# A change to a kernel

A Trainium2 kernel in Tile. Each change is traced through the code before it is run; then its result is given, and at the end why.

## The inputs

From the reference program:

~~~python
kernel_name = 'mk_flamingo_gated_d1_seqx_r4_4e5f4d'
~~~

The reference program's inputs, by name, type and shape:

~~~text
x: float32 [8, 256, 512]
ctx_2048: float32 [8, 256, 512]
mask_BxS2_bk0: bool [8, 256]
g_xattn: float32 [1]
g_ffn: float32 [1]
L0_ffn_w_router: float32 [8, 512]
L0_ffn_w_gate: float32 [8, 192, 512]
L0_ffn_w_up: float32 [8, 192, 512]
L0_ffn_w_down: float32 [8, 512, 192]
~~~

## The kernel

This version passes the check below.

~~~python
import math
from contextlib import ExitStack
import concourse.bass as bass
import concourse.tile as tile
from concourse import mybir
from concourse.masks import make_identity
from concourse._compat import with_exitstack
FP = mybir.dt.float32
I32 = mybir.dt.int32
U32 = mybir.dt.uint32
AF = mybir.ActivationFunctionType
ALU = mybir.AluOpType
AX = mybir.AxisListType
PSUM = bass.MemoryType.PSUM
DRAM = bass.MemoryType.DRAM
PE, DVE, ACT, POOL, SP = (getattr(mybir.EngineType, n) for n in ("PE", "DVE", "Activation", "Pool", "SP"))
P = 128
B, S, D, M = 8, 256, 512, 256
E, I = 8, 192
T = B * S
TT = S // P
NT = T // P
HC = D // P
MC = M // P
IH = I // 2
NQ = 2 * NT + E - 1
EPS = 1e-5
SC = 1.0 / math.sqrt(D)
BIG = 1e30
@with_exitstack
def gated_xattn_moe(ctx: ExitStack, tc: tile.TileContext, x, ctxn, ctxT, mask, g_x, g_f, wr, wgu, wd, out):
    nc = tc.nc
    const = ctx.enter_context(tc.tile_pool(name="const", bufs=1))
    wp = ctx.enter_context(tc.tile_pool(name="w", bufs=1))
    xp = ctx.enter_context(tc.tile_pool(name="x", bufs=NT))
    cp = ctx.enter_context(tc.tile_pool(name="ctx", bufs=3))
    wk = ctx.enter_context(tc.tile_pool(name="work", bufs=1))
    sm_ = ctx.enter_context(tc.tile_pool(name="small", bufs=4))
    rt = ctx.enter_context(tc.tile_pool(name="route", bufs=1))
    ps = ctx.enter_context(tc.tile_pool(name="ps", bufs=8, space=PSUM))
    dr = ctx.enter_context(tc.tile_pool(name="dr", bufs=1, space=DRAM))
    def row(shape, name):
        return wk.tile(shape, FP, tag="row", bufs=10, name=name)
    def half(shape, name):
        return wk.tile(shape, FP, tag="half", bufs=8, name=name)
    def bank(shape, name):
        return ps.tile(shape, FP, tag="ps", name=name)
    ident = const.tile([P, P], FP, name="ident")
    make_identity(nc, ident)
    ones = const.tile([P, P], FP, name="ones")
    nc.gpsimd.memset(ones, 1.0)
    below = const.tile([P, P], FP, name="below")
    nc.gpsimd.affine_select(out=below, in_=ones, pattern=[[1, P]], compare_op=ALU.is_gt, fill=0.0,
                            base=0, channel_multiplier=-1)
    col = const.tile([P, P], FP, name="col")
    nc.gpsimd.iota(col, pattern=[[1, P]], base=0, channel_multiplier=0, allow_small_or_imprecise_dtypes=True)
    tok = const.tile([P, NT], FP, name="tok")
    nc.gpsimd.iota(tok, pattern=[[P, NT]], base=0, channel_multiplier=1, allow_small_or_imprecise_dtypes=True)
    cnt = const.tile([P, NT], FP, name="cnt")
    nc.gpsimd.iota(cnt, pattern=[[P, NT]], base=0, channel_multiplier=0, allow_small_or_imprecise_dtypes=True)
    keep = const.tile([P, E, NT], FP, name="keep")
    nc.gpsimd.memset(keep, 1.0)
    nc.gpsimd.memset(keep[:, :, 0:1], 0.0)
    mhalf = const.tile([P, 1], FP, name="mhalf")
    nc.gpsimd.memset(mhalf, -0.5)
    xs, cs = [], []
    for b in range(B):
        for t in range(TT):
            xt = xp.tile([P, D], FP, tag="xt", name=f"x_{b}_{t}")
            xs.append(xt)
    def load_batch(b):
        for t in range(TT):
            r = b * S + t * P
            nc.sync.dma_start(out=xs[b * TT + t], in_=x[r:r + P, :])
        mk = cp.tile([P, M], mask.dtype, tag="mk", name=f"mk_{b}")
        nc.sync.dma_start(out=mk, in_=mask[b:b + 1, :].broadcast_to([P, M]))
        cT = cp.tile([P, HC, M], FP, tag="cT", name=f"cT_{b}")
        nc.sync.dma_start(out=cT, in_=ctxT[b])
        cn = cp.tile([P, MC, D], FP, tag="cn", name=f"cn_{b}")
        nc.sync.dma_start(out=cn, in_=ctxn[b].rearrange("(c p) d -> p c d", p=P))
        cs.append((mk, cT, cn))
    load_batch(0)
    gates = const.tile([P, 2], FP, name="gates")
    nc.sync.dma_start(out=gates[:, 0:1], in_=g_x.unsqueeze(0).broadcast_to([P, 1]))
    nc.sync.dma_start(out=gates[:, 1:2], in_=g_f.unsqueeze(0).broadcast_to([P, 1]))
    tg = const.tile([P, 2], FP, name="tg")
    nc.scalar.activation(tg, gates, AF.Tanh)
    hg = const.tile([P, 1], FP, name="hg")
    nc.vector.tensor_scalar(hg, tg[:, 1:2], 0.5, None, ALU.mult)
    wr_sb = wp.tile([P, HC, E], FP, name="wr_sb")
    nc.sync.dma_start(out=wr_sb, in_=wr)
    load_batch(1)
    load_batch(2)
    wgu_sb = wp.tile([P, HC, E * 2 * I], FP, name="wgu_sb")
    wd_sb = wp.tile([IH, 2, E * D], FP, name="wd_sb")
    def load_expert(e):
        nc.sync.dma_start(out=wgu_sb[:, :, e * 2 * I:(e + 1) * 2 * I], in_=wgu[:, :, e * 2 * I:(e + 1) * 2 * I])
        nc.sync.dma_start(out=wd_sb[:, :, e * D:(e + 1) * D], in_=wd[:, :, e * D:(e + 1) * D])
    xn_d = dr.tile([T, D], FP, name="xn_d")
    y_d = dr.tile([NQ * P, D], FP, name="y_d")
    lg = rt.tile([P, NT, E], FP, name="lg")
    mx = rt.tile([P, NT, 8], FP, name="mx")
    ix = rt.tile([P, NT, 8], U32, name="ix")
    KEEP = {}
    def stats(src, nm):
        st = sm_.tile([P, 6], FP, tag="st", name=f"st_{nm}")
        nc.vector.bn_stats(st, src)
        mv = sm_.tile([P, 2], FP, tag="mv", name=f"mv_{nm}")
        nc.vector.bn_aggr(mv, st)
        rs = sm_.tile([P, 1], FP, tag="rs", name=f"rs_{nm}")
        nc.vector.tensor_scalar(mv[:, 1:2], mv[:, 1:2], EPS, None, ALU.add)
        nc.gpsimd.tensor_tensor(rs, mv[:, 1:2], mhalf, ALU.pow)
        return mv, rs
    def turned(src, nm, n=P):
        pt = bank([P, HC, n], f"pt_{nm}")
        for c in range(HC):
            nc.tensor.transpose(pt[:, c, :], src[:, c * P:(c + 1) * P], ident)
        dst = wk.tile([P, HC, n], FP, tag="xT", bufs=4, name=f"xT_{nm}")
        nc.scalar.copy(dst, pt)
        return dst
    def batch_head(b):
        mk = cs[b][0]
        neg = half([P, M], f"neg_{b}")
        nc.vector.tensor_scalar(neg, mk, -1.0, BIG, ALU.add, ALU.mult)
        vg = sm_.tile([P, 1], FP, tag="vg", name=f"vg_{b}")
        nc.vector.tensor_reduce(vg, mk, AX.X, ALU.max)
        nc.vector.tensor_mul(vg, vg, tg[:, 0:1])
        KEEP["neg", b], KEEP["vg", b] = neg, vg
    def a_stats(i):
        KEEP["mva", i], KEEP["rsa", i] = stats(xs[i], f"a{i}")
    def a_norm(i):
        mv, rs = KEEP.pop(("mva", i)), KEEP.pop(("rsa", i))
        nb = sm_.tile([P, 1], FP, tag="nb", name=f"nb_{i}")
        nc.vector.scalar_tensor_tensor(nb, mv[:, 0:1], -1.0, rs, ALU.mult, ALU.mult)
        y = row([P, D], f"xa_{i}")
        nc.scalar.activation(y, xs[i], AF.Identity, bias=nb, scale=rs)
        KEEP["xa", i] = y
    def a_turn(i):
        KEEP["xaT", i] = turned(KEEP.pop(("xa", i)), f"a{i}")
    def a_scores(i):
        xT, cT = KEEP.pop(("xaT", i)), cs[i // TT][1]
        psc = bank([P, M], f"psc_{i}")
        for c in range(HC):
            nc.tensor.matmul(psc, lhsT=xT[:, c, :], rhs=cT[:, c, :], start=(c == 0), stop=(c == HC - 1))
        sc = half([P, M], f"sc_{i}")
        nmx = sm_.tile([P, 1], FP, tag="nmx", name=f"nmx_{i}")
        nc.vector.tensor_tensor_reduce(sc, psc, KEEP["neg", i // TT], -SC, BIG, ALU.add, ALU.min, nmx)
        pr = half([P, M], f"pr_{i}")
        den = sm_.tile([P, 1], FP, tag="den", name=f"den_{i}")
        nc.scalar.activation(pr, sc, AF.Exp, bias=nmx, scale=-1.0, accum_out=den)
        r = sm_.tile([P, 1], FP, tag="r", name=f"r_{i}")
        KEEP["pr", i], KEEP["r", i], KEEP["den", i] = pr, r, den
    def a_probs(i):
        pr = KEEP.pop(("pr", i))
        ppt = bank([P, MC, P], f"ppt_{i}")
        for c in range(MC):
            nc.tensor.transpose(ppt[:, c, :], pr[:, c * P:(c + 1) * P], ident)
        prT = half([P, MC, P], f"prT_{i}")
        nc.scalar.copy(prT, ppt)
        r, den = KEEP["r", i], KEEP.pop(("den", i))
        nc.vector.reciprocal(r, den)
        nc.vector.tensor_mul(r, r, KEEP["vg", i // TT])
        KEEP["prT", i] = prT
    def a_values(i):
        prT, cn = KEEP.pop(("prT", i)), cs[i // TT][2]
        pav = bank([P, D], f"pav_{i}")
        for c in range(MC):
            nc.tensor.matmul(pav, lhsT=prT[:, c, :], rhs=cn[:, c, :], start=(c == 0), stop=(c == MC - 1))
        nc.vector.scalar_tensor_tensor(xs[i], pav, KEEP.pop(("r", i)), xs[i], ALU.mult, ALU.add)
        KEEP["mvf", i], KEEP["rsf", i] = stats(xs[i], f"f{i}")
    def f_norm(i):
        mv, rs = KEEP.pop(("mvf", i)), KEEP.pop(("rsf", i))
        y = row([P, D], f"xf_{i}")
        nc.vector.tensor_scalar(y, xs[i], mv[:, 0:1], rs, ALU.subtract, ALU.mult)
        nc.gpsimd.dma_start(out=xn_d[i * P:(i + 1) * P, :], in_=y)
        KEEP["xf", i] = y
    def f_turn(i):
        KEEP["xfT", i] = turned(KEEP.pop(("xf", i)), f"f{i}")
    def f_logits(i):
        xT = KEEP.pop(("xfT", i))
        plg = bank([P, E], f"plg_{i}")
        for c in range(HC):
            nc.tensor.matmul(plg, lhsT=xT[:, c, :], rhs=wr_sb[:, c, :], start=(c == 0), stop=(c == HC - 1))
        nc.vector.tensor_copy(lg[:, i, :], plg)
        nc.vector.max(mx[:, i, :], lg[:, i, :])
        nc.vector.max_index(ix[:, i, :], mx[:, i, :], lg[:, i, :])
    def on(f, i):
        if 0 <= i < NT:
            f(i)
    with tc.manual_schedule(engines={PE, DVE, ACT, POOL, SP}):
        a_stats(0)
        batch_head(0)
        a_stats(1)
        a_norm(0)
        for s in range(NT + 5):
            on(a_stats, s + 2)
            on(a_turn, s)
            on(a_norm, s + 1)
            on(f_logits, s - 4)
            on(a_probs, s - 2)
            if s % TT == 0 and 0 < s < NT:
                batch_head(s // TT)
            on(a_scores, s - 1)
            on(a_values, s - 2)
            on(f_turn, s - 3)
            on(f_norm, s - 2)
            if s % TT == 1 and s // TT + 3 < B:
                load_batch(s // TT + 3)
            if 3 <= s < 3 + E:
                load_expert(s - 3)
    K2 = 2 * NT
    ixf = rt.tile([P, NT, 2], FP, name="ixf")
    nc.vector.tensor_copy(ixf, ix[:, :, 0:2])
    ex = rt.tile([P, NT], FP, name="ex")
    nc.vector.tensor_sub(ex, mx[:, :, 1], mx[:, :, 0])
    nc.scalar.activation(ex, ex, AF.Exp)
    w12 = rt.tile([P, 2, NT], FP, name="w12")
    one = rt.tile([P, NT], FP, name="one")
    nc.vector.tensor_scalar(one, ex, 1.0, None, ALU.add)
    nc.vector.reciprocal(one, one)
    nc.vector.tensor_scalar(w12[:, 0, :], one, hg, None, ALU.mult)
    nc.vector.tensor_mul(w12[:, 1, :], ex, w12[:, 0, :])
    m1 = rt.tile([P, E, NT], FP, name="m1")
    m2 = rt.tile([P, E, NT], FP, name="m2")
    both = rt.tile([P, E, NT], FP, name="both")
    ecol = col[:, 0:E].unsqueeze(2).broadcast_to([P, E, NT])
    for m, k in ((m1, 0), (m2, 1)):
        nc.vector.tensor_tensor(m, ecol, ixf[:, :, k].unsqueeze(1).broadcast_to([P, E, NT]), ALU.is_equal)
    nc.vector.tensor_add(both, m1, m2)
    ppx = bank([P, E, NT], "ppx")
    nc.tensor.matmul(ppx, lhsT=below, rhs=both, start=True, stop=True)
    ptt = bank([P, E, NT], "ptt")
    nc.tensor.matmul(ptt, lhsT=ones, rhs=both, start=True, stop=True)
    tot = rt.tile([P, E, NT], FP, name="tot")
    nc.vector.tensor_copy(tot, ptt)
    inc = rt.tile([P, E, NT], FP, name="inc")
    nc.vector.tensor_tensor_scan(inc.rearrange("p e t -> p (e t)"), keep.rearrange("p e t -> p (e t)"),
                                 tot.rearrange("p e t -> p (e t)"), 0.0, ALU.mult, ALU.add)
    rank = rt.tile([P, E, NT], FP, name="rank")
    nc.vector.tensor_sub(rank, inc, tot)
    nc.vector.tensor_add(rank, rank, ppx)
    more = rt.tile([P, E, NT], FP, name="more")
    nc.vector.tensor_tensor(more, inc[:, :, NT - 1:NT].broadcast_to([P, E, NT]),
                            cnt.unsqueeze(1).broadcast_to([P, E, NT]), ALU.is_gt)
    nti = rt.tile([P, E], FP, name="nti")
    nc.vector.tensor_reduce(nti, more, AX.X, ALU.add)
    end = rt.tile([P, E], FP, name="end")
    nc.vector.tensor_tensor_scan(end, ones[:, 0:E], nti, 0.0, ALU.mult, ALU.add)
    base = rt.tile([P, E], FP, name="base")
    nc.vector.tensor_sub(base, end, nti)
    nc.vector.scalar_tensor_tensor(rank, base.unsqueeze(2).broadcast_to([P, E, NT]), float(P), rank, ALU.mult, ALU.add)
    pos = rt.tile([P, 2, NT], FP, name="pos")
    for k, m in enumerate((m1, m2)):
        nc.vector.tensor_mul(m, m, rank)
        nc.vector.tensor_reduce(pos[:, k, :], m.rearrange("p e t -> p t e"), AX.X, ALU.add)
    posi = rt.tile([P, 2, NT], I32, name="posi")
    nc.vector.tensor_copy(posi, pos)
    qr_i = rt.tile([P, 2, K2], I32, name="qr_i")
    flat = posi.rearrange("p k t -> p (k t)")
    nc.vector.tensor_scalar(qr_i[:, 0, :], flat, 7, None, ALU.arith_shift_right)
    nc.vector.tensor_scalar(qr_i[:, 1, :], flat, P - 1, None, ALU.bitwise_and)
    qr = rt.tile([P, 2, K2], FP, name="qr")
    nc.vector.tensor_copy(qr, qr_i)
    later = rt.tile([1, NQ, E - 1], FP, name="later")
    nc.vector.tensor_tensor(later, col[0:1, 0:NQ].unsqueeze(2).broadcast_to([1, NQ, E - 1]),
                            end[0:1, 0:E - 1].unsqueeze(1).broadcast_to([1, NQ, E - 1]), ALU.is_ge)
    eq = rt.tile([1, NQ], FP, name="eq")
    nc.vector.tensor_reduce(eq, later, AX.X, ALU.add)
    eqi = rt.tile([1, NQ], I32, name="eqi")
    nc.vector.tensor_copy(eqi, eq)
    val = rt.tile([P, K2, 2, NQ], FP, name="val")
    at_q = rt.tile([P, K2, NQ], FP, name="at_q")
    nc.vector.tensor_tensor(at_q, col[:, 0:NQ].unsqueeze(1).broadcast_to([P, K2, NQ]),
                            qr[:, 0, :].unsqueeze(2).broadcast_to([P, K2, NQ]), ALU.is_equal)
    for k in range(2):
        nc.vector.tensor_tensor(val[:, k * NT:(k + 1) * NT, 0, :], at_q[:, k * NT:(k + 1) * NT, :],
                                tok.unsqueeze(2).broadcast_to([P, NT, NQ]), ALU.mult)
    nc.vector.tensor_tensor(val[:, :, 1, :], at_q,
                            w12.rearrange("p k t -> p (k t)").unsqueeze(2).broadcast_to([P, K2, NQ]), ALU.mult)
    plist = bank([P, 2 * NQ], "plist")
    CH = 8
    for c in range(K2 // CH):
        at_r = rt.tile([P, CH, P], FP, tag="at_r", bufs=2, name=f"at_r_{c}")
        nc.vector.tensor_tensor(at_r, col.unsqueeze(1).broadcast_to([P, CH, P]),
                                qr[:, 1, c * CH:(c + 1) * CH].unsqueeze(2).broadcast_to([P, CH, P]), ALU.is_equal)
        for j in range(CH):
            k = c * CH + j
            nc.tensor.matmul(plist, lhsT=at_r[:, j, :], rhs=val[:, k].rearrange("p a q -> p (a q)"),
                             start=(k == 0), stop=(k == K2 - 1))
    ids = rt.tile([P, NQ], U32, name="ids")
    nc.vector.tensor_copy(ids, plist[:, 0:NQ])
    wq = rt.tile([P, NQ], FP, name="wq")
    nc.vector.tensor_copy(wq, plist[:, NQ:2 * NQ])
    xgT, gu, hh = {}, {}, {}
    ex_q = {}
    def gather(q):
        xg = row([P, D], f"xg_{q}")
        nc.gpsimd.indirect_dma_start(out=xg, out_offset=None, in_=xn_d[:, :],
                                     in_offset=bass.IndirectOffsetOnAxis(ap=ids[:, q:q + 1], axis=0))
        return xg
    def turn(q):
        xgT[q] = turned(xg[q], f"g{q}")
    def gate_up(q):
        v = nc.values_load(eqi[0:1, q:q + 1], engines=[PE], min_val=0, max_val=E - 1,
                           skip_runtime_bounds_check_because="a sum of seven comparisons")
        ex_q[q] = v
        pgu = bank([P, 2 * I], f"pgu_{q}")
        for c in range(HC):
            nc.tensor.matmul(pgu, lhsT=xgT[q][:, c, :], rhs=wgu_sb[:, c, bass.ds(v * (2 * I), 2 * I)],
                             start=(c == 0), stop=(c == HC - 1))
        th = half([P, I], f"th_{q}")
        nc.scalar.activation(th, pgu[:, 0:I], AF.Tanh, scale=0.5)
        nc.vector.scalar_tensor_tensor(th, th, 1.0, pgu[:, 0:I], ALU.add, ALU.mult)
        h = half([P, I], f"h_{q}")
        nc.vector.tensor_mul(h, th, pgu[:, I:2 * I])
        hh[q] = h
    hTs = {}
    def flip(q):
        pht = bank([IH, 2, P], f"pht_{q}")
        for k in range(2):
            nc.tensor.transpose(pht[:, k, :], hh[q][:, k * IH:(k + 1) * IH], ident)
        hT = half([IH, 2, P], f"hT_{q}")
        nc.vector.tensor_copy(hT, pht)
        hTs[q] = hT
    def down(q):
        hT = hTs[q]
        py = bank([P, D], f"py_{q}")
        for k in range(2):
            nc.tensor.matmul(py, lhsT=hT[:, k, :], rhs=wd_sb[:, k, bass.ds(ex_q[q] * D, D)],
                             start=(k == 0), stop=(k == 1))
        y = row([P, D], f"y_{q}")
        nc.scalar.activation(y, py, AF.Copy, scale=wq[:, q:q + 1])
        nc.sync.dma_start(out=y_d[q * P:(q + 1) * P, :], in_=y)
    AHEAD = 4
    xg = [gather(q) for q in range(AHEAD)]
    with tc.manual_schedule(engines={PE, DVE, ACT, POOL}):
        turn(0)
        turn(1)
        for q in range(NQ + 2):
            if q + AHEAD < NQ:
                xg.append(gather(q + AHEAD))
            if q < NQ:
                gate_up(q)
            if 1 <= q <= NQ:
                flip(q - 1)
            if q + 2 < NQ:
                turn(q + 2)
            if q >= 2:
                down(q - 2)
    for g in range(NT):
        yy = []
        for k in range(2):
            yg = row([P, D], f"yg_{g}_{k}")
            nc.gpsimd.indirect_dma_start(out=yg, out_offset=None, in_=y_d[:, :],
                                         in_offset=bass.IndirectOffsetOnAxis(ap=posi[:, k, g:g + 1].bitcast(U32), axis=0))
            yy.append(yg)
        for yg in yy:
            nc.vector.tensor_add(xs[g], xs[g], yg)
        nc.sync.dma_start(out=out[g * P:(g + 1) * P, :], in_=xs[g])
def kernel(x, ctx_2048, mask_BxS2_bk0, g_xattn, g_ffn, L0_ffn_w_router, L0_ffn_w_gate, L0_ffn_w_up, L0_ffn_w_down):
    import numpy as np
    import concourse.bacc as bacc
    from concourse.bass_utils import run_bass_kernel_spmd
    x, ctxn, mask, g_x, g_f, wr, wg, wu, wd = (np.asarray(a) for a in (
        x, ctx_2048, mask_BxS2_bk0, g_xattn, g_ffn, L0_ffn_w_router, L0_ffn_w_gate, L0_ffn_w_up, L0_ffn_w_down))
    c = np.ascontiguousarray
    wgu = np.concatenate([wg, wu], axis=1)
    arrays = {
        "x": c(x.reshape(T, D)),
        "ctxn": c(ctxn),
        "ctxT": c(ctxn.reshape(B, M, HC, P).transpose(0, 3, 2, 1)),
        "mask": c(mask),
        "g_x": c(g_x),
        "g_f": c(g_f),
        "wr": c(wr.reshape(E, HC, P).transpose(2, 1, 0)),
        "wgu": c(wgu.reshape(E * 2 * I, HC, P).transpose(2, 1, 0)),
        "wd": c(wd.reshape(E, D, 2, IH).transpose(3, 2, 0, 1).reshape(IH, 2, E * D)),
    }
    nc = bacc.Bacc("TRN2", target_bir_lowering=False, num_devices=1)
    args = [nc.dram_tensor(k, a.shape, mybir.dt.from_np(a.dtype), kind="ExternalInput").ap() for k, a in arrays.items()]
    args.append(nc.dram_tensor("out", (T, D), FP, kind="ExternalOutput").ap())
    with tile.TileContext(nc) as tc:
        gated_xattn_moe(tc, *args)
    r = run_bass_kernel_spmd(nc, [arrays], core_ids=[0])
    return r.results[0]["out"].reshape(B, S, D)
~~~

## The check

Each version is built for the chip and then run in the instruction-level simulator with its race detector on. The run must end, and the outputs must be finite and agree with the reference within bounds. A version can fail by a data race, a semaphore race, a deadlock, NaN or inf, wrong values, a read of memory that it has not written, or a refusal by the build. The simulator fills memory that was never written with NaN and refuses most reads of bytes that still belong to an earlier tile. Tile gives a tile its slot at its first write; tiles of one tag take their slots in the order in which the code first writes them, while other ready work may be reordered; a deadlock over slots is found when the kernel is built. The race detector takes semaphore waits and drains, with what follows from them, as order. Queue order serves between TensorE's matmuls and transposes, except in the row-tile case below; on another engine it does not order a compute instruction's write after an earlier compute instruction's read, whatever the distance. It also counts as data races, when nothing orders them, two engines on one PSUM bank and 32-partition quadrant, reads included; two matmuls from different row tiles of one tiling mode into one bank and quadrant; and two Pool instructions in which different Q7 cores both read or both write the same 16 partitions, the cores being counted from each operand's start partition. A wait on an engine's compute instruction covers its earlier compute instructions. Most reads of SBUF or PSUM bytes last written under another tensor's name are refused, padding included.

## Change 1, to the kernel above

~~~diff
--- before.py
+++ after.py
@@ -23,7 +23,13 @@
 HC = D // P
 MC = M // P
 IH = I // 2
-NQ = 2 * NT + E - 1
+EJ = E + 1
+NL = 2 * EJ
+LT = T // P
+NQ = NT + E - 1
+Q2 = 32
+NS = Q2 + NQ
+N0 = NT + 3
 EPS = 1e-5
 SC = 1.0 / math.sqrt(D)
 BIG = 1e30
@@ -49,20 +55,34 @@
     make_identity(nc, ident)
     ones = const.tile([P, P], FP, name="ones")
     nc.gpsimd.memset(ones, 1.0)
+    mhalf = const.tile([P, 1], FP, name="mhalf")
+    nc.gpsimd.memset(mhalf, -0.5)
+    warm = const.tile([P, 1], FP, name="warm")
+    nc.scalar.activation(warm, mhalf, AF.Exp)
     below = const.tile([P, P], FP, name="below")
     nc.gpsimd.affine_select(out=below, in_=ones, pattern=[[1, P]], compare_op=ALU.is_gt, fill=0.0,
                             base=0, channel_multiplier=-1)
-    col = const.tile([P, P], FP, name="col")
-    nc.gpsimd.iota(col, pattern=[[1, P]], base=0, channel_multiplier=0, allow_small_or_imprecise_dtypes=True)
-    tok = const.tile([P, NT], FP, name="tok")
-    nc.gpsimd.iota(tok, pattern=[[P, NT]], base=0, channel_multiplier=1, allow_small_or_imprecise_dtypes=True)
-    cnt = const.tile([P, NT], FP, name="cnt")
-    nc.gpsimd.iota(cnt, pattern=[[P, NT]], base=0, channel_multiplier=0, allow_small_or_imprecise_dtypes=True)
-    keep = const.tile([P, E, NT], FP, name="keep")
+    rest = const.tile([P, P], FP, name="rest")
+    nc.gpsimd.affine_select(out=rest, in_=ones, pattern=[[-1, P]], compare_op=ALU.is_ge, fill=0.0,
+                            base=0, channel_multiplier=1)
+    ecol = const.tile([P, 2, EJ], FP, name="ecol")
+    nc.gpsimd.iota(ecol, pattern=[[0, 2], [1, EJ]], base=0, channel_multiplier=0, allow_small_or_imprecise_dtypes=True)
+    lbase = const.tile([1, NL], FP, name="lbase")
+    nc.gpsimd.iota(lbase, pattern=[[T, NL]], base=0, channel_multiplier=0, allow_small_or_imprecise_dtypes=True)
+    ltile = const.tile([P, NL], FP, name="ltile")
+    nc.gpsimd.iota(ltile, pattern=[[-LT, NL]], base=0, channel_multiplier=0, allow_small_or_imprecise_dtypes=True)
+    nc.gpsimd.tensor_scalar(ltile[:, E:EJ], ltile[:, E:EJ], float(Q2), None, ALU.add)
+    keep = const.tile([P, NL], FP, name="keep")
     nc.gpsimd.memset(keep, 1.0)
-    nc.gpsimd.memset(keep[:, :, 0:1], 0.0)
-    mhalf = const.tile([P, 1], FP, name="mhalf")
-    nc.gpsimd.memset(mhalf, -0.5)
+    nc.gpsimd.memset(keep[:, E:EJ], 0.0)
+    qv = const.tile([P, 1], FP, name="qv")
+    nc.gpsimd.iota(qv, pattern=[[0, 1]], base=0, channel_multiplier=1, allow_small_or_imprecise_dtypes=True)
+    iw = const.tile([P, NT, 2, 2], FP, name="iw")
+    nc.gpsimd.iota(iw[:, :, :, 0], pattern=[[P, NT], [0, 2]], base=0, channel_multiplier=1,
+                   allow_small_or_imprecise_dtypes=True)
+    none = const.tile([P, NL * LT, 2], FP, name="none")
+    nc.gpsimd.memset(none, 0.0)
+    nc.gpsimd.memset(none[:, :, 0:1], float(T))
     xs, cs = [], []
     for b in range(B):
         for t in range(TT):
@@ -84,9 +104,7 @@
     nc.sync.dma_start(out=gates[:, 0:1], in_=g_x.unsqueeze(0).broadcast_to([P, 1]))
     nc.sync.dma_start(out=gates[:, 1:2], in_=g_f.unsqueeze(0).broadcast_to([P, 1]))
     tg = const.tile([P, 2], FP, name="tg")
-    nc.scalar.activation(tg, gates, AF.Tanh)
     hg = const.tile([P, 1], FP, name="hg")
-    nc.vector.tensor_scalar(hg, tg[:, 1:2], 0.5, None, ALU.mult)
     wr_sb = wp.tile([P, HC, E], FP, name="wr_sb")
     nc.sync.dma_start(out=wr_sb, in_=wr)
     load_batch(1)
@@ -96,11 +114,17 @@
     def load_expert(e):
         nc.sync.dma_start(out=wgu_sb[:, :, e * 2 * I:(e + 1) * 2 * I], in_=wgu[:, :, e * 2 * I:(e + 1) * 2 * I])
         nc.sync.dma_start(out=wd_sb[:, :, e * D:(e + 1) * D], in_=wd[:, :, e * D:(e + 1) * D])
-    xn_d = dr.tile([T, D], FP, name="xn_d")
-    y_d = dr.tile([NQ * P, D], FP, name="y_d")
-    lg = rt.tile([P, NT, E], FP, name="lg")
+    xn_d = dr.tile([T + 1, D], FP, name="xn_d")
+    x2_d = dr.tile([T + 1, D], FP, name="x2_d")
+    acc_d = dr.tile([T + 1, D], FP, name="acc_d")
+    list_d = dr.tile([NL * T, 2], FP, name="list_d")
+    nc.gpsimd.dma_start(out=list_d.rearrange("(p r) c -> p r c", p=P), in_=none)
+    for d in (xn_d, x2_d, acc_d):
+        nc.gpsimd.dma_start(out=d[T:T + 1, :], in_=none[0:1].rearrange("p r c -> p (r c)")[:, 0:D])
     mx = rt.tile([P, NT, 8], FP, name="mx")
     ix = rt.tile([P, NT, 8], U32, name="ix")
+    rank = bank([P, NL], "rank")
+    nc.tensor.matmul(rank, lhsT=ones[0:1, :], rhs=lbase, start=True, stop=True)
     KEEP = {}
     def stats(src, nm):
         st = sm_.tile([P, 6], FP, tag="st", name=f"st_{nm}")
@@ -124,7 +148,6 @@
         nc.vector.tensor_scalar(neg, mk, -1.0, BIG, ALU.add, ALU.mult)
         vg = sm_.tile([P, 1], FP, tag="vg", name=f"vg_{b}")
         nc.vector.tensor_reduce(vg, mk, AX.X, ALU.max)
-        nc.vector.tensor_mul(vg, vg, tg[:, 0:1])
         KEEP["neg", b], KEEP["vg", b] = neg, vg
     def a_stats(i):
         KEEP["mva", i], KEEP["rsa", i] = stats(xs[i], f"a{i}")
@@ -159,7 +182,7 @@
         nc.scalar.copy(prT, ppt)
         r, den = KEEP["r", i], KEEP.pop(("den", i))
         nc.vector.reciprocal(r, den)
-        nc.vector.tensor_mul(r, r, KEEP["vg", i // TT])
+        nc.vector.tensor_scalar(r, r, KEEP["vg", i // TT], tg[:, 0:1], ALU.mult, ALU.mult)
         KEEP["prT", i] = prT
     def a_values(i):
         prT, cn = KEEP.pop(("prT", i)), cs[i // TT][2]
@@ -172,7 +195,8 @@
         mv, rs = KEEP.pop(("mvf", i)), KEEP.pop(("rsf", i))
         y = row([P, D], f"xf_{i}")
         nc.vector.tensor_scalar(y, xs[i], mv[:, 0:1], rs, ALU.subtract, ALU.mult)
-        nc.gpsimd.dma_start(out=xn_d[i * P:(i + 1) * P, :], in_=y)
+        nc.sync.dma_start(out=x2_d[i * P:(i + 1) * P, :], in_=xs[i])
+        nc.sync.dma_start(out=xn_d[i * P:(i + 1) * P, :], in_=y)
         KEEP["xf", i] = y
     def f_turn(i):
         KEEP["xfT", i] = turned(KEEP.pop(("xf", i)), f"f{i}")
@@ -181,9 +205,46 @@
         plg = bank([P, E], f"plg_{i}")
         for c in range(HC):
             nc.tensor.matmul(plg, lhsT=xT[:, c, :], rhs=wr_sb[:, c, :], start=(c == 0), stop=(c == HC - 1))
-        nc.vector.tensor_copy(lg[:, i, :], plg)
-        nc.vector.max(mx[:, i, :], lg[:, i, :])
-        nc.vector.max_index(ix[:, i, :], mx[:, i, :], lg[:, i, :])
+        KEEP["plg", i] = plg
+    def f_choose(i):
+        plg = KEEP.pop(("plg", i))
+        nc.vector.max(mx[:, i, :], plg)
+        nc.vector.max_index(ix[:, i, :], mx[:, i, :], plg)
+        m = sm_.tile([P, 2, EJ], FP, tag="m", name=f"m_{i}")
+        nc.vector.tensor_tensor(m, ecol, ix[:, i, 0:2].unsqueeze(2).broadcast_to([P, 2, EJ]), ALU.is_equal)
+        KEEP["m", i] = m
+        if i % TT == TT - 1:
+            weights(i - TT + 1, i + 1)
+    def weights(lo, hi):
+        n = hi - lo
+        d = sm_.tile([P, n], FP, tag="d", name=f"d_{lo}")
+        nc.vector.tensor_sub(d, mx[:, lo:hi, 1], mx[:, lo:hi, 0])
+        nc.scalar.activation(d, d, AF.Exp)
+        o = sm_.tile([P, n], FP, tag="o", name=f"o_{lo}")
+        nc.vector.tensor_scalar(o, d, 1.0, None, ALU.add)
+        nc.vector.reciprocal(o, o)
+        nc.vector.tensor_scalar(iw[:, lo:hi, 0, 1], o, hg, None, ALU.mult)
+        nc.vector.tensor_mul(iw[:, lo:hi, 1, 1], d, iw[:, lo:hi, 0, 1])
+    def f_rank(i):
+        m = KEEP["m", i].rearrange("p k e -> p (k e)")
+        nc.tensor.matmul(rank, lhsT=below, rhs=m, start=False, stop=True)
+        at = sm_.tile([P, 2, EJ], FP, tag="at", name=f"at_{i}")
+        nc.vector.tensor_mul(at, KEEP["m", i], rank.rearrange("p (k e) -> p k e", k=2))
+        pos = sm_.tile([P, 2], U32, tag="pos", name=f"pos_{i}")
+        with nc.allow_low_precision(reason="whole numbers under 2 ** 16"):
+            nc.vector.tensor_reduce(pos, at, AX.X, ALU.add)
+        nc.tensor.matmul(rank, lhsT=rest, rhs=KEEP.pop(("m", i)).rearrange("p k e -> p (k e)"), start=False, stop=True)
+        KEEP["pos", i] = pos
+    def f_list(i):
+        pos = KEEP.pop(("pos", i))
+        for k in range(2):
+            free(nc.gpsimd.indirect_dma_start(
+                out=list_d[:, :], out_offset=bass.IndirectOffsetOnAxis(ap=pos[:, k:k + 1], axis=0),
+                in_=iw[:, i, k, :], in_offset=None), "list")
+    def free(inst, group):
+        inst = inst.ins
+        tc.declare_no_dep(inst, group=group, reason="other rows")
+        tc.add_to_no_dep_group(group, inst)
     def on(f, i):
         if 0 <= i < NT:
             f(i)
@@ -192,171 +253,148 @@
         batch_head(0)
         a_stats(1)
         a_norm(0)
-        for s in range(NT + 5):
+        for s in range(NT + 6):
             on(a_stats, s + 2)
             on(a_turn, s)
             on(a_norm, s + 1)
+            if s == 1:
+                nc.scalar.activation(tg, gates, AF.Tanh)
+                nc.vector.tensor_scalar(hg, tg[:, 1:2], 0.5, None, ALU.mult)
             on(f_logits, s - 4)
+            on(f_rank, s - 5)
             on(a_probs, s - 2)
             if s % TT == 0 and 0 < s < NT:
                 batch_head(s // TT)
             on(a_scores, s - 1)
+            on(f_choose, s - 4)
             on(a_values, s - 2)
             on(f_turn, s - 3)
             on(f_norm, s - 2)
+            on(f_list, s - 5)
             if s % TT == 1 and s // TT + 3 < B:
                 load_batch(s // TT + 3)
             if 3 <= s < 3 + E:
                 load_expert(s - 3)
-    K2 = 2 * NT
-    ixf = rt.tile([P, NT, 2], FP, name="ixf")
-    nc.vector.tensor_copy(ixf, ix[:, :, 0:2])
-    ex = rt.tile([P, NT], FP, name="ex")
-    nc.vector.tensor_sub(ex, mx[:, :, 1], mx[:, :, 0])
-    nc.scalar.activation(ex, ex, AF.Exp)
-    w12 = rt.tile([P, 2, NT], FP, name="w12")
-    one = rt.tile([P, NT], FP, name="one")
-    nc.vector.tensor_scalar(one, ex, 1.0, None, ALU.add)
-    nc.vector.reciprocal(one, one)
-    nc.vector.tensor_scalar(w12[:, 0, :], one, hg, None, ALU.mult)
-    nc.vector.tensor_mul(w12[:, 1, :], ex, w12[:, 0, :])
-    m1 = rt.tile([P, E, NT], FP, name="m1")
-    m2 = rt.tile([P, E, NT], FP, name="m2")
-    both = rt.tile([P, E, NT], FP, name="both")
-    ecol = col[:, 0:E].unsqueeze(2).broadcast_to([P, E, NT])
-    for m, k in ((m1, 0), (m2, 1)):
-        nc.vector.tensor_tensor(m, ecol, ixf[:, :, k].unsqueeze(1).broadcast_to([P, E, NT]), ALU.is_equal)
-    nc.vector.tensor_add(both, m1, m2)
-    ppx = bank([P, E, NT], "ppx")
-    nc.tensor.matmul(ppx, lhsT=below, rhs=both, start=True, stop=True)
-    ptt = bank([P, E, NT], "ptt")
-    nc.tensor.matmul(ptt, lhsT=ones, rhs=both, start=True, stop=True)
-    tot = rt.tile([P, E, NT], FP, name="tot")
-    nc.vector.tensor_copy(tot, ptt)
-    inc = rt.tile([P, E, NT], FP, name="inc")
-    nc.vector.tensor_tensor_scan(inc.rearrange("p e t -> p (e t)"), keep.rearrange("p e t -> p (e t)"),
-                                 tot.rearrange("p e t -> p (e t)"), 0.0, ALU.mult, ALU.add)
-    rank = rt.tile([P, E, NT], FP, name="rank")
-    nc.vector.tensor_sub(rank, inc, tot)
-    nc.vector.tensor_add(rank, rank, ppx)
-    more = rt.tile([P, E, NT], FP, name="more")
-    nc.vector.tensor_tensor(more, inc[:, :, NT - 1:NT].broadcast_to([P, E, NT]),
-                            cnt.unsqueeze(1).broadcast_to([P, E, NT]), ALU.is_gt)
-    nti = rt.tile([P, E], FP, name="nti")
-    nc.vector.tensor_reduce(nti, more, AX.X, ALU.add)
-    end = rt.tile([P, E], FP, name="end")
-    nc.vector.tensor_tensor_scan(end, ones[:, 0:E], nti, 0.0, ALU.mult, ALU.add)
-    base = rt.tile([P, E], FP, name="base")
-    nc.vector.tensor_sub(base, end, nti)
-    nc.vector.scalar_tensor_tensor(rank, base.unsqueeze(2).broadcast_to([P, E, NT]), float(P), rank, ALU.mult, ALU.add)
-    pos = rt.tile([P, 2, NT], FP, name="pos")
-    for k, m in enumerate((m1, m2)):
-        nc.vector.tensor_mul(m, m, rank)
-        nc.vector.tensor_reduce(pos[:, k, :], m.rearrange("p e t -> p t e"), AX.X, ALU.add)
-    posi = rt.tile([P, 2, NT], I32, name="posi")
-    nc.vector.tensor_copy(posi, pos)
-    qr_i = rt.tile([P, 2, K2], I32, name="qr_i")
-    flat = posi.rearrange("p k t -> p (k t)")
-    nc.vector.tensor_scalar(qr_i[:, 0, :], flat, 7, None, ALU.arith_shift_right)
-    nc.vector.tensor_scalar(qr_i[:, 1, :], flat, P - 1, None, ALU.bitwise_and)
-    qr = rt.tile([P, 2, K2], FP, name="qr")
-    nc.vector.tensor_copy(qr, qr_i)
-    later = rt.tile([1, NQ, E - 1], FP, name="later")
-    nc.vector.tensor_tensor(later, col[0:1, 0:NQ].unsqueeze(2).broadcast_to([1, NQ, E - 1]),
-                            end[0:1, 0:E - 1].unsqueeze(1).broadcast_to([1, NQ, E - 1]), ALU.is_ge)
-    eq = rt.tile([1, NQ], FP, name="eq")
-    nc.vector.tensor_reduce(eq, later, AX.X, ALU.add)
-    eqi = rt.tile([1, NQ], I32, name="eqi")
-    nc.vector.tensor_copy(eqi, eq)
-    val = rt.tile([P, K2, 2, NQ], FP, name="val")
-    at_q = rt.tile([P, K2, NQ], FP, name="at_q")
-    nc.vector.tensor_tensor(at_q, col[:, 0:NQ].unsqueeze(1).broadcast_to([P, K2, NQ]),
-                            qr[:, 0, :].unsqueeze(2).broadcast_to([P, K2, NQ]), ALU.is_equal)
-    for k in range(2):
-        nc.vector.tensor_tensor(val[:, k * NT:(k + 1) * NT, 0, :], at_q[:, k * NT:(k + 1) * NT, :],
-                                tok.unsqueeze(2).broadcast_to([P, NT, NQ]), ALU.mult)
-    nc.vector.tensor_tensor(val[:, :, 1, :], at_q,
-                            w12.rearrange("p k t -> p (k t)").unsqueeze(2).broadcast_to([P, K2, NQ]), ALU.mult)
-    plist = bank([P, 2 * NQ], "plist")
-    CH = 8
-    for c in range(K2 // CH):
-        at_r = rt.tile([P, CH, P], FP, tag="at_r", bufs=2, name=f"at_r_{c}")
-        nc.vector.tensor_tensor(at_r, col.unsqueeze(1).broadcast_to([P, CH, P]),
-                                qr[:, 1, c * CH:(c + 1) * CH].unsqueeze(2).broadcast_to([P, CH, P]), ALU.is_equal)
-        for j in range(CH):
-            k = c * CH + j
-            nc.tensor.matmul(plist, lhsT=at_r[:, j, :], rhs=val[:, k].rearrange("p a q -> p (a q)"),
-                             start=(k == 0), stop=(k == K2 - 1))
-    ids = rt.tile([P, NQ], U32, name="ids")
-    nc.vector.tensor_copy(ids, plist[:, 0:NQ])
-    wq = rt.tile([P, NQ], FP, name="wq")
-    nc.vector.tensor_copy(wq, plist[:, NQ:2 * NQ])
-    xgT, gu, hh = {}, {}, {}
-    ex_q = {}
-    def gather(q):
-        xg = row([P, D], f"xg_{q}")
-        nc.gpsimd.indirect_dma_start(out=xg, out_offset=None, in_=xn_d[:, :],
+        u = rt.tile([P, NL], I32, name="u")
+        nc.vector.tensor_scalar(u, rank, float(P - 1), None, ALU.add)
+        nc.vector.tensor_scalar(u, u, 7, None, ALU.arith_shift_right)
+        nti = rt.tile([P, NL], FP, name="nti")
+        nc.vector.tensor_tensor(nti, u, ltile, ALU.add)
+        end = rt.tile([P, NL], FP, name="end")
+        nc.vector.tensor_tensor_scan(end, keep, nti, 0.0, ALU.mult, ALU.add)
+        past = rt.tile([P, NL - 1], FP, name="past")
+        nc.vector.tensor_scalar(past, end[:, 0:NL - 1], qv, None, ALU.is_le)
+        j = rt.tile([P, 1], FP, name="j")
+        nc.vector.tensor_reduce(j, past, AX.X, ALU.add)
+        begin = rt.tile([P, 1], FP, name="begin")
+        nc.vector.tensor_tensor_reduce(past, past, end[:, 0:NL - 1], 1.0, 0.0, ALU.mult, ALU.max, begin)
+        at = rt.tile([P, 1], FP, name="at")
+        nc.vector.tensor_scalar(at, j, float(LT), qv, ALU.mult, ALU.add)
+        src = rt.tile([P, 1], U32, name="src")
+        nc.vector.tensor_sub(src, at, begin)
+        lists = rt.tile([NS, P, 2], FP, name="lists")
+        nc.gpsimd.indirect_dma_start(out=lists.rearrange("q r c -> q (r c)"), out_offset=None,
+                                     in_=list_d.rearrange("(q r) c -> q (r c)", r=P),
+                                     in_offset=bass.IndirectOffsetOnAxis(ap=src[0:NS, :], axis=0))
+        pj = bank([1, NS], "pj")
+        nc.tensor.transpose(pj, j[0:NS, :], ident[0:NS, 0:NS])
+        eqi = rt.tile([1, NS], I32, name="eqi")
+        nc.vector.tensor_scalar(eqi[:, 0:Q2], pj[:, 0:Q2], float(E - 1), None, ALU.min)
+        nc.vector.tensor_scalar(eqi[:, Q2:NS], pj[:, Q2:NS], float(EJ), float(E - 1), ALU.subtract, ALU.min)
+        nt_i = rt.tile([1, 2], I32, name="nt_i")
+        nc.vector.tensor_copy(nt_i[:, 0:1], end[0:1, E - 1:E])
+        nc.vector.tensor_scalar(nt_i[:, 1:2], end[0:1, NL - 1:NL], float(Q2), None, ALU.subtract)
+        pid = bank([P, 2, NS], "pid")
+        for c in range(2):
+            nc.tensor.transpose(pid[:, c, :], lists[:, :, c], ident[0:NS, 0:NS])
+        ids = rt.tile([P, NS], U32, name="ids")
+        nc.vector.tensor_copy(ids, pid[:, 0, :])
+        wq = rt.tile([P, NS], FP, name="wq")
+        nc.vector.tensor_copy(wq, pid[:, 1, :])
+    def gather(src, q, name):
+        g = row([P, D], f"{name}_{q}")
+        nc.gpsimd.indirect_dma_start(out=g, out_offset=None, in_=src[:, :],
                                      in_offset=bass.IndirectOffsetOnAxis(ap=ids[:, q:q + 1], axis=0))
-        return xg
+        KEEP[name, q] = g
+    def scatter(dst, q, z, group):
+        free(nc.gpsimd.indirect_dma_start(out=dst, out_offset=bass.IndirectOffsetOnAxis(ap=ids[:, q:q + 1], axis=0),
+                                          in_=z, in_offset=None, bounds_check=T - 1, oob_is_err=False), group)
     def turn(q):
-        xgT[q] = turned(xg[q], f"g{q}")
+        KEEP["xgT", q] = turned(KEEP.pop(("xg", q)), f"g{q}")
     def gate_up(q):
         v = nc.values_load(eqi[0:1, q:q + 1], engines=[PE], min_val=0, max_val=E - 1,
-                           skip_runtime_bounds_check_because="a sum of seven comparisons")
-        ex_q[q] = v
+                           skip_runtime_bounds_check_because="a count of comparisons, at most E - 1")
+        KEEP["v", q] = v
+        xgT = KEEP.pop(("xgT", q))
         pgu = bank([P, 2 * I], f"pgu_{q}")
         for c in range(HC):
-            nc.tensor.matmul(pgu, lhsT=xgT[q][:, c, :], rhs=wgu_sb[:, c, bass.ds(v * (2 * I), 2 * I)],
+            nc.tensor.matmul(pgu, lhsT=xgT[:, c, :], rhs=wgu_sb[:, c, bass.ds(v * (2 * I), 2 * I)],
                              start=(c == 0), stop=(c == HC - 1))
         th = half([P, I], f"th_{q}")
         nc.scalar.activation(th, pgu[:, 0:I], AF.Tanh, scale=0.5)
         nc.vector.scalar_tensor_tensor(th, th, 1.0, pgu[:, 0:I], ALU.add, ALU.mult)
         h = half([P, I], f"h_{q}")
         nc.vector.tensor_mul(h, th, pgu[:, I:2 * I])
-        hh[q] = h
-    hTs = {}
+        KEEP["h", q] = h
     def flip(q):
+        h = KEEP.pop(("h", q))
         pht = bank([IH, 2, P], f"pht_{q}")
         for k in range(2):
-            nc.tensor.transpose(pht[:, k, :], hh[q][:, k * IH:(k + 1) * IH], ident)
+            nc.tensor.transpose(pht[:, k, :], h[:, k * IH:(k + 1) * IH], ident)
         hT = half([IH, 2, P], f"hT_{q}")
         nc.vector.tensor_copy(hT, pht)
-        hTs[q] = hT
+        KEEP["hT", q] = hT
     def down(q):
-        hT = hTs[q]
+        hT, v = KEEP.pop(("hT", q)), KEEP.pop(("v", q))
         py = bank([P, D], f"py_{q}")
         for k in range(2):
-            nc.tensor.matmul(py, lhsT=hT[:, k, :], rhs=wd_sb[:, k, bass.ds(ex_q[q] * D, D)],
+            nc.tensor.matmul(py, lhsT=hT[:, k, :], rhs=wd_sb[:, k, bass.ds(v * D, D)],
                              start=(k == 0), stop=(k == 1))
-        y = row([P, D], f"y_{q}")
-        nc.scalar.activation(y, py, AF.Copy, scale=wq[:, q:q + 1])
-        nc.sync.dma_start(out=y_d[q * P:(q + 1) * P, :], in_=y)
-    AHEAD = 4
-    xg = [gather(q) for q in range(AHEAD)]
-    with tc.manual_schedule(engines={PE, DVE, ACT, POOL}):
-        turn(0)
-        turn(1)
-        for q in range(NQ + 2):
-            if q + AHEAD < NQ:
-                xg.append(gather(q + AHEAD))
-            if q < NQ:
-                gate_up(q)
-            if 1 <= q <= NQ:
-                flip(q - 1)
-            if q + 2 < NQ:
-                turn(q + 2)
-            if q >= 2:
-                down(q - 2)
-    for g in range(NT):
-        yy = []
-        for k in range(2):
-            yg = row([P, D], f"yg_{g}_{k}")
-            nc.gpsimd.indirect_dma_start(out=yg, out_offset=None, in_=y_d[:, :],
-                                         in_offset=bass.IndirectOffsetOnAxis(ap=posi[:, k, g:g + 1].bitcast(U32), axis=0))
-            yy.append(yg)
-        for yg in yy:
-            nc.vector.tensor_add(xs[g], xs[g], yg)
-        nc.sync.dma_start(out=out[g * P:(g + 1) * P, :], in_=xs[g])
+        if q < Q2:
+            x2 = KEEP.pop(("x2", q))
+            nc.vector.scalar_tensor_tensor(x2, py, wq[:, q:q + 1], x2, ALU.mult, ALU.add)
+            scatter(acc_d[:, :], q, x2, "acc")
+        else:
+            y = row([P, D], f"y_{q}")
+            nc.scalar.activation(y, py, AF.Copy, scale=wq[:, q:q + 1])
+            KEEP["y", q] = y
+    def add(q):
+        y, a = KEEP.pop(("y", q)), KEEP.pop(("acc", q))
+        nc.vector.tensor_add(y, y, a)
+        scatter(out, q, y, "out")
+    AHEAD, LAG = 4, 4
+    def run(qs, side=None, after=None):
+        n = len(qs)
+        def at(f, s, *more):
+            if 0 <= s < n:
+                f(*more[:1], qs[s], *more[1:]) if more else f(qs[s])
+        for s in range(min(AHEAD, n)):
+            at(gather, s, xn_d, "xg")
+        for s in range(min(2, n)):
+            at(turn, s)
+        for s in range(n + LAG):
+            at(gather, s + AHEAD, xn_d, "xg")
+            if s < n and qs[s] < Q2:
+                at(gather, s, x2_d, "x2")
+            at(gate_up, s)
+            at(flip, s - 1)
+            at(turn, s + 2)
+            at(down, s - 2)
+            if side and s >= 2 and s - 2 < n and qs[s - 2] == after:
+                side()
+            if 0 <= s - 3 < n and qs[s - 3] >= Q2:
+                at(gather, s - 3, acc_d, "acc")
+            if 0 <= s - LAG < n and qs[s - LAG] >= Q2:
+                at(add, s - LAG)
+    def more_tiles(k):
+        if N0 < NQ:
+            v = nc.values_load(nt_i[0:1, k:k + 1], engines=[PE, DVE, ACT, POOL, SP], min_val=0, max_val=NQ,
+                               skip_runtime_bounds_check_because="tiles that the lists fill")
+            with tc.If(v > N0):
+                run(range(k * Q2 + N0, k * Q2 + NQ))
+    with tc.manual_schedule(engines={PE, DVE, ACT, POOL, SP}):
+        run([*range(N0), *range(Q2, Q2 + N0)], lambda: more_tiles(0), N0 - 1)
+        more_tiles(1)
 def kernel(x, ctx_2048, mask_BxS2_bk0, g_xattn, g_ffn, L0_ffn_w_router, L0_ffn_w_gate, L0_ffn_w_up, L0_ffn_w_down):
     import numpy as np
     import concourse.bacc as bacc
~~~

### Trace

1. The diff, hunk by hunk.
- Constants: EJ=9, NL=18, LT=16, NQ=23, Q2=32, NS=55, N0=19.
- Const tiles: adds `warm`, `rest`, `ecol`, `lbase`, `ltile`, `qv`, `iw` [128,16,2,2], `none` [128,288,2]; `keep` becomes [128,18]; drops `col`, `tok`, `cnt`.
- The `tg` and `hg` writes leave the prologue.
- DRAM: `xn_d`, `x2_d`, `acc_d` get T+1 rows; `list_d` is new; `rank` is a long-lived tile of tag `ps`.
- The `tg[:, 0:1]` factor moves from `batch_head` to `a_probs`.
- `f_norm` stores `xs[i]` and `y` from the sync queue.
- `f_logits` is split; `f_choose`, `weights`, `f_rank`, `f_list`, `free` are new.
- The loop runs to NT+6; the routing is rewritten; the expert phase scatters into `acc_d` and `out`, with two `tc.If` blocks.

2. `tg` and `hg`. Both are written at s=1. `a_probs(0)` reads `tg` at s=2 and `weights(0, 2)` reads `hg` at s=5. Both reads follow the writes.

3. DRAM fills. `list_d` has 36864 rows, 288 per partition, which matches `none`. Every row becomes (2048, 0). Row T of the three buffers takes 512 of the 576 floats in `none[0:1]`, alternating 2048 and 0, all finite. Padding ids point at that row.

4. `rank`. The first matmul, with `start=True`, writes 2048·n into column n on all 128 partitions, so all four quadrants are covered. The Trainium skill, PSUM — Partial Sum Buffer, states that `last_mm` has no effect and the bits stay set until the next `first_mm` on that bank, that a synchronised read inside a group is allowed, and it warns that another `first_mm` in the same bank breaks the sum. `rank` is a live tile padded to its own bank, so no other group clears it. `below` is 1 where column > partition and `rest` is 1 where partition ≥ column, so the two sum to ones, and each `f_rank` adds the tile's full count. The largest value is 17·2048, exact in fp32. The read of `rank` by `tensor_mul` lies between the two matmuls as tracked accesses of one tile.

5. PSUM slots. `rank` holds one of 8. In one trip the others are `pt_a`, `plg`, `ppt`, `psc`, `pav`, `pt_f`: six, each consumed within the trip, `plg` by `f_choose(s - 4)`. The peak is 7, which fits.

6. Who writes the weights in `iw`, and when are they first read? The iota writes only `iw[:, :, :, 0]`. Column 1 is written only by `weights`: `iw[:, lo:hi, 0, 1]` and `iw[:, lo:hi, 1, 1]`. `weights` is called from `f_choose` under `if i % TT == TT - 1`, so for odd i. The reader is `in_=iw[:, i, k, :]` in `f_list`.
- s=4: `f_choose(0)`, no `weights`; `f_list(-1)` is skipped.
- s=5: `f_rank(0)`; `f_choose(1)` calls `weights(0, 2)`; `f_list(0)` comes later in the body and finds tile 0 written.
- s=6: `f_choose(2)`, none; `f_list(1)` reads what s=5 wrote.
- s=11: `weights(6, 8)`, then `f_list(6)`.
- s=19: `weights(14, 16)`, `f_list(14)`; s=20: `f_list(15)`.
The line order `on(f_choose, s - 4)` before `on(f_list, s - 5)` closes the suspicion.

7. The scatters into `list_d`. `pos[:, k]` is the list base plus the token's rank, unique within a DMA, and first and second choices use different lists (columns 0..8 and 9..17). `free` removes dependencies inside the group "list". The 32 scatters all name `list_d[:, :]`, but their rows are disjoint. The fill and the `lists` gather are outside the group. The bodies of `declare_no_dep` and `add_to_no_dep_group` are not printed; the printed lines drop only edges between group members.

8. Tile arithmetic. `u` = 16n + ceil(count/128); adding `ltile` leaves the tile count, plus 32 at column 8. `keep` is 0 at column 8, so `end[8]` = 32. With 256 tokens per expert, `end` = 2,4,…,16,32,34,…,48,48.
- q=3: j=1, begin=2, `src` = 16+3−2 = 17, second tile of list 1.
- q=20: j=8, begin=16, `src` = 132, inside the empty list 8 (128..143).
- q=31: `src` = 143, since `end[7]` = 16.
- q=32: j=9, begin=32, `src` = 144; expert min(9−9, 7) = 0.
- q=54: j=17, begin=48, `src` = 278 < 288.
At most 16+7 = 23 tiles per choice exist, matching NQ. `end[17]` equals `end[16]` because list 17 is empty. `src` is non-negative on all partitions. The transposes read 55 partitions from partition 0 with a matching `ident` slice; `pid` takes 440 bytes.

9. Is `acc_d` complete before it is gathered? The list is 0..18, 32..50, n=38. `down(18)` runs at s=20, then `side()` emits the `If` for tiles 19..22. The first `acc` gather needs `qs[s - 3] >= Q2`, so s=22. Every first-choice scatter precedes it in program order, and the gather is outside group "acc", so it keeps its waits. If the `If` is skipped, at most 19 tiles exist and all tokens are written. Each token appears once in the second lists, so every row of `out` is written once.

10. Padding rows in `scatter`. Their index 2048 repeats, but `bounds_check=T - 1, oob_is_err=False` marks it out of range, so row T of `acc_d` is not written and `out` is not overrun. Padded rows compute finite values: inputs of 2048 give gate values whose tanh saturates, and the weight is 0.

11. `row` slots (10). First half, trip s: `xg` s+2..s+4 before the turn, up to four with s+1 pending release, and `x2` s−2..s plus a scatter in flight: about 8. At the `If` at s=20: `turn(s + 2)` has consumed position 22, so positions 23 and 24 stay live outside, 2 slots. Inside: four `xg` gathered, two released by turns, then `xg` up to 3 and `x2` up to 3: 2+4+3 = 9 at most. Second half: `xg` 3, `y` s−4..s−2 3, `acc` 2: 8. In the last `If` nothing is held outside: at most 4+3+2 = 9.

12. `xT` slots (4) at the first `If`. At s=20, `gate_up` has consumed position 20; `turn` has made 21 and 22, which stay live until after the `If`. Inside, `turn` makes 19 and 20, filling all four. At inner s=0, `gate_up(19)` is written before `turn(21)` and frees a slot; then 20 and 21 are live, and the pattern repeats with two inside. The count is exactly 4, with no cycle: each releasing matmul precedes the transposes on TensorE. In `half` (8): outside `h` of 20 and `hT` of 19; inside at most `th`, two `h`, two `hT`. The total is 7.

13. Operands. No GpSimd instruction or DMA touches PSUM. Each VectorE instruction has at most one PSUM tensor input. `v` values used after the `If` are loaded outside it. The uint32 reduce carries `allow_low_precision`. The `begin` reduce accumulates into fp32. SBUF loses `val`, `at_q` and `at_r` and gains the 2304-byte `none`, so it shrinks.

14. Semaphores across `tc.If`. Gathers for positions 23 and 24 are issued before the block and consumed after it. All five engines load the condition. Tile generates these waits, and no manual semaphore appears.

15. Weighing. No certain fault was found. The riskiest new access is the `acc_d` gather after scatters freed of mutual order; the placement of `side()` at `qs[s - 2] == after`, two trips ahead of the first gather, closes it. Next come the exactly full `xT` tag at the `If` and the repeated accumulation into `rank`. A slot deadlock or a refusal at build remains possible but follows from no printed line. The version is expected to pass.

Verdict before the run: it passes the check (chance of passing: 62 in 100).

### Result

The version deadlocked.

~~~text
DeadlockException: Deadlock detected!
Tile xT_g19_2521 (needed by I-2499, BassTileConditionalBlock from kernel.py::393) is waiting for a slot of tag 'xT' of pool 'work' (bufs=4); only 2 of that tag's slots are held (by xT_g34_2447, xT_g35_2483), but this control-flow block can't start until as many are free as its body uses.
If the tiles on a line above must be live at the same time, raise bufs= for their tag or give some of them another tag.
  line 420, in kernel: with tile.TileContext(nc) as tc:
~~~

## Trying a fix

The message says `xT_g19`, first needed by the conditional block, waits for a slot of tag `xT` (bufs=4) while `xT_g34` and `xT_g35` hold two. A block starts only when all the slots that its body uses, and its tiles do not already hold, are free. At s=20 `side()` follows `turn(s + 2)`, so positions 21 and 22, that is 34 and 35, await a `gate_up` written after the block. The body turns tiles 19 to 22, so its claim, likely four, cannot fit beside them. The change's `side` call set this off. Tag `half` carries `h_33` and `hT_32` over the block too, and `row` two gathers. One repair is to make these slots free at the block. Raising `xT` alone leaves the other tags carried; ending each run before its block clears all.

~~~diff
--- before.py
+++ after.py
@@ -364,5 +364,5 @@
         scatter(out, q, y, "out")
     AHEAD, LAG = 4, 4
-    def run(qs, side=None, after=None):
+    def run(qs):
         n = len(qs)
         def at(f, s, *more):
@@ -381,6 +381,4 @@
             at(turn, s + 2)
             at(down, s - 2)
-            if side and s >= 2 and s - 2 < n and qs[s - 2] == after:
-                side()
             if 0 <= s - 3 < n and qs[s - 3] >= Q2:
                 at(gather, s - 3, acc_d, "acc")
@@ -394,5 +392,7 @@
                 run(range(k * Q2 + N0, k * Q2 + NQ))
     with tc.manual_schedule(engines={PE, DVE, ACT, POOL, SP}):
-        run([*range(N0), *range(Q2, Q2 + N0)], lambda: more_tiles(0), N0 - 1)
+        run(range(N0))
+        more_tiles(0)
+        run(range(Q2, Q2 + N0))
         more_tiles(1)
 def kernel(x, ctx_2048, mask_BxS2_bk0, g_xattn, g_ffn, L0_ffn_w_router, L0_ffn_w_gate, L0_ffn_w_up, L0_ffn_w_down):
~~~

Every tile of `xT`, `half`, `row` and `ps` made in a run now has its last use before the next block, so all 4, 8, 10 and 8 slots can be free when it starts. The `acc_d` gathers still follow every first-choice scatter, and no space is added. The risk left is a fault that the build stopped short of: the freed scatters, the accumulation into `rank`, or a race around the conditional blocks. That outweighs any slot risk. Chance of passing: 77 in 100.

The patched version stopped with an error in the simulator.

~~~text
RuntimeError: I-478: start=False matmul into rank_172 outside an open accumulation group in that PSUM bank (none started, already stopped, or the data belongs to another group): missing start=True?
~~~

### A second try, on top of the first

The run shows that the first fault is gone: the build finished and the simulator ran. A fault that it hid now shows. I-478 is a `start=False` matmul into `rank` while no accumulation group is open in its bank. The seed matmul has `stop=True`, so the group is closed before the first `f_rank`, whose `below` and `rest` matmuls both say `start=False, stop=True`. Each later one would meet the same closed group. All other chains open with `c == 0` or `k == 0`. One repair is to give every matmul into the bank a legal group and still carry the counts. Leaving one group open would make `tensor_mul` read an unfinished sum; carrying the total in SBUF needs only complete groups and a seed by iota on all partitions.

~~~diff
--- before.py
+++ after.py
@@ -63,11 +63,8 @@
     nc.gpsimd.affine_select(out=below, in_=ones, pattern=[[1, P]], compare_op=ALU.is_gt, fill=0.0,
                             base=0, channel_multiplier=-1)
-    rest = const.tile([P, P], FP, name="rest")
-    nc.gpsimd.affine_select(out=rest, in_=ones, pattern=[[-1, P]], compare_op=ALU.is_ge, fill=0.0,
-                            base=0, channel_multiplier=1)
     ecol = const.tile([P, 2, EJ], FP, name="ecol")
     nc.gpsimd.iota(ecol, pattern=[[0, 2], [1, EJ]], base=0, channel_multiplier=0, allow_small_or_imprecise_dtypes=True)
-    lbase = const.tile([1, NL], FP, name="lbase")
-    nc.gpsimd.iota(lbase, pattern=[[T, NL]], base=0, channel_multiplier=0, allow_small_or_imprecise_dtypes=True)
+    rank = const.tile([P, NL], FP, name="rank")
+    nc.gpsimd.iota(rank, pattern=[[T, NL]], base=0, channel_multiplier=0, allow_small_or_imprecise_dtypes=True)
     ltile = const.tile([P, NL], FP, name="ltile")
     nc.gpsimd.iota(ltile, pattern=[[-LT, NL]], base=0, channel_multiplier=0, allow_small_or_imprecise_dtypes=True)
@@ -124,6 +121,4 @@
     mx = rt.tile([P, NT, 8], FP, name="mx")
     ix = rt.tile([P, NT, 8], U32, name="ix")
-    rank = bank([P, NL], "rank")
-    nc.tensor.matmul(rank, lhsT=ones[0:1, :], rhs=lbase, start=True, stop=True)
     KEEP = {}
     def stats(src, nm):
@@ -228,11 +223,14 @@
     def f_rank(i):
         m = KEEP["m", i].rearrange("p k e -> p (k e)")
-        nc.tensor.matmul(rank, lhsT=below, rhs=m, start=False, stop=True)
+        pm = bank([P, 2, NL], f"pm_{i}")
+        nc.tensor.matmul(pm[:, 0, :], lhsT=below, rhs=m, start=True, stop=True)
+        nc.tensor.matmul(pm[:, 1, :], lhsT=ones, rhs=m, start=True, stop=True)
         at = sm_.tile([P, 2, EJ], FP, tag="at", name=f"at_{i}")
-        nc.vector.tensor_mul(at, KEEP["m", i], rank.rearrange("p (k e) -> p k e", k=2))
+        nc.vector.tensor_add(at.rearrange("p k e -> p (k e)"), rank, pm[:, 0, :])
+        nc.vector.tensor_mul(at, at, KEEP.pop(("m", i)))
         pos = sm_.tile([P, 2], U32, tag="pos", name=f"pos_{i}")
         with nc.allow_low_precision(reason="whole numbers under 2 ** 16"):
             nc.vector.tensor_reduce(pos, at, AX.X, ALU.add)
-        nc.tensor.matmul(rank, lhsT=rest, rhs=KEEP.pop(("m", i)).rearrange("p k e -> p (k e)"), start=False, stop=True)
+        nc.vector.tensor_add(rank, rank, pm[:, 1, :])
         KEEP["pos", i] = pos
     def f_list(i):
~~~

Each matmul into `pm` opens and closes its own group in disjoint columns, and no `start=False` is left there. `pm` takes the bank that `rank` held, so the loop's peak stays at 7 of 8. All sums are whole numbers below 2 to the 16th, exact in fp32, and each addition reads one PSUM input. The risk left lies in parts not yet simulated: the scatters freed of mutual order, the rounding into `u`, and the conditional blocks. Chance of passing: 70 in 100.

The patched version passed the check.

The run confirms that complete groups in `pm`, with the total carried in SBUF, get past the error at I-478, and that nothing behind it fails the check; the patched version was not run on a chip. For the check the patch cures the fault. It gives up the running sum in PSUM, and the first try's hunks, kept here, give up the overlap of the two halves around the first block.

## Why change 1 failed

Two rules decide. The first is the message's own: a `tc.If` waits at entry for the slots that its body uses, so here, where `tc.manual_schedule` fixes the order on all five engines, releases written behind it cannot help. The number needed is not printed; it exceeds two. The original kernel had no `If`.

The second comes from the simulator's error: to pass the group check that the simulator makes here, a `start=False` matmul needs an accumulation group that is open in its bank, and `stop=True` closes it. The Trainium skill, PSUM — Partial Sum Buffer, states that `last_mm` leaves the bits set, so on silicon the later matmuls into `rank` would still add after the seed; here only the checker objects. Before the change each chain of several matmuls set `start` only on its first and `stop` only on its last, and `below` and `ones` each fed one complete matmul into a bank of its own.

On a chip. The build stops while the instructions are being ordered, so no program exists and nothing reaches a chip.

The trace in hindsight. Step 12 found the place and both held tiles, then closed wrongly: "The count is exactly 4, with no cycle". It assumed, unchecked, that slots inside the `If` are handed out and recycled tile by tile as in straight-line code, and compared the number live at once with the slots, not the body's demand at entry. With no margin and an unverified counting rule, step 15 should have weighed the deadlock as more than "possible".

The same assumption underlies "The total is 7" for `half` and step 11's "2+4+3 = 9" for `row`; neither was tested with tiles held outside. In the patched version the last body makes 12 `row` tiles on 10 slots and 12 `half` tiles on 8, and it passed, so a body may make more tiles than its tag has slots when none is held outside.

Step 4 had the hardware's rule for `last_mm` and stopped there. It did not ask whether the simulator lets a `start=False` matmul follow a `stop=True`, a flag pattern that the kernel had nowhere before. Step 15 named the accumulation into `rank` as a risk but gave no rule to test it by.

To carry over. When a `tc.If` is placed in the middle of a software pipeline, list for each tag the tiles written before the block and read after it. If there are any, compare the slots left with the tiles of that tag that the body makes, up to the tag's `bufs`, not only with the number live at once inside it. For a sum kept in PSUM, follow `start` and `stop` through every matmul as the checker does, not only as the hardware's bits do.
